# A change to a kernel

A Trainium2 kernel in raw Bass. Each change is traced through the code before it is run; then its result is given, and at the end why.

## The inputs

From the reference program:

~~~python
kernel_name = 'mk_flamingo_gated_d1_seqx_r8_1b50e6'
~~~

The reference program's inputs, by name, type and shape:

~~~text
x: float32 [32, 64, 256]
ctx_2048: float32 [32, 64, 256]
mask_BxSx4224_bf0: bool [32, 64, 528]
g_xattn: float32 [1]
g_ffn: float32 [1]
L0_xattn_wq: float32 [256, 256]
L0_xattn_wk: float32 [256, 256]
L0_xattn_wv: float32 [256, 256]
L0_xattn_wo: float32 [256, 256]
L0_ffn_gate_w: float32 [8, 256]
L0_ffn_expert_fc1: float32 [8, 176, 256]
L0_ffn_expert_fc2: float32 [8, 176, 256]
L0_ffn_expert_proj: float32 [8, 256, 176]
L0_ffn_shared_fc1: float32 [704, 256]
L0_ffn_shared_fc2: float32 [704, 256]
L0_ffn_shared_proj: float32 [256, 704]
L0_ffn_shared_gate_w: float32 [1, 256]
~~~

## The kernel

This version passes the check below. Parts that the changes do not touch are left out, as marked.

~~~python
from contextlib import ExitStack
import concourse.bass as bass
from concourse import mybir
P = 128
N_TOK, D = 2048, 256
KD = D // P
SEQ = 64
CH = 512
N_CH = N_TOK // CH
TPC = CH // P
N_T = N_TOK // P
N_E, TOP = 8, 2
# ... lines 13 to 16 left out
F_S = 704
S_FULL = F_S // P
# ... lines 19 to 29 stand in the diff
SW_W = SFC_W + S_BLK * D
SW_PIECE = SW_W // N_CH
EFC_W = N_E * KD * 2 * F_E
EPJ_W = N_E * 2 * D
E_PER_CH = 5
E_PIECES = 2 * E_PER_CH
E_PIECE = 973
EW_W = E_PIECES * E_PIECE
assert EW_W >= EFC_W + EPJ_W and SW_PIECE * N_CH == SW_W
C_ID = 0
C_HALF = C_ID + P
C_EPS = C_HALF + TPC
# ... lines 42 to 51 stand in the diff
U32 = mybir.dt.uint32
I32 = mybir.dt.int32
ALU = mybir.AluOpType
ACT = mybir.ActivationFunctionType
AX_X = mybir.AxisListType.X
def ds(start, size):
    return slice(start, start + size) if isinstance(start, int) else bass.ds(start, size)
# ... lines 59 to 62 left out
def build(nc, x, ctx_t, wa, sw, ew, rw, gates, consts, rconsts, out):
    with ExitStack() as stack:
        def sb(name, shape, dt):
            return stack.enter_context(nc.sbuf_tensor(name, shape, dt))
        def sem(name):
# ... lines 68 to 74 stand in the diff
        out_c = out.rearrange("(c j p) d -> c p j d", j=TPC, p=P)
        EW = [sb(f"ew_{s}", [P, EW_W], F32R) for s in ("hi", "lo")]
        SW = [sb(f"sw_{s}", [P, SW_W], F32R) for s in ("hi", "lo")]
        XT = [sb(f"xt_{s}", [P, N_CH, KD, CH], F32R) for s in ("hi", "lo")]
# ... lines 79 to 93 left out
        XN = sb("xn2_all", [P, N_T, ROW], F32)
        ST = sb("weight_stage", [P, 2, 1024], F32)
        STF = ST[:].rearrange("p r n -> p (r n)")[:, 0:SW_PIECE]
        WK = sb("work", [P, 6400], F32)
        C = sb("consts_sb", [P, C_W], F32)
        RWF = sb("router_f", [P, KD, RW_COLS], F32)
        G = sb("gates_sb", [P, 2], F32)
        TG = sb("tanh_gates", [P, 2], F32)
# ... lines 102 to 112 stand in the diff
        STH = WK[:, 0:1024].rearrange("p (r n) -> p r n", r=2)
        SHF = WK[:, 1024:2048].rearrange("p (r n) -> p r n", r=2)
        SX2 = WK[:, 2048:3072].rearrange("p (j n) -> p j n", j=TPC)
        EY = WK[:, 3072:4096].rearrange("p (r n) -> p r n", r=4)
        EX = WK[:, 4096:4096 + 4 * ROW].rearrange("p (r n) -> p r n", r=4)
# ... lines 118 to 120 left out
        XNR = XN[:, :, 0:D]
        PAY = sb("payload", [P, TOP, N_T, 2], F32)
        IX = sb("dest_of_slot", [P, SLOT_TILES], U32)
        WS = sb("weight_of_slot", [P, SLOT_TILES], F32)
        st1 = sb("ln1_stats", [P, TPC, 6], F32)
# ... lines 126 to 128 left out
        mv2 = sb("ln2_mean_var", [P, TPC, 2], F32)
        rs2 = sb("ln2_rstd", [P, TPC], F32)
        nmx = sb("neg_max", [P, 2], F32)
# ... lines 132 to 150 stand in the diff
        d_zl = [sem(f"d_zload{c}") for c in range(N_CH)]
        g_pay, g_c1, e_ix = map(sem, ("g_payload", "g_c1", "e_ix"))
        zeroed, tanh_g, rw_hi, rw_lo = map(sem, ("zeroed", "tanh_g", "rw_hi", "rw_lo"))
        wa_hi, wa_lo, sw_hi, sw_lo, ew_hi, ew_lo = map(
            sem, ("wa_hi", "wa_lo", "sw_hi", "sw_lo", "ew_hi", "ew_lo"))
        p_vo, a_wvo, v_wvo = map(sem, ("p_wvo", "a_wvo", "v_wvo"))
        p_xt, p_qk, p_v, p_sc, p_pt, p_av, p_x2t, p_rt, p_lg = map(
            sem, ("p_xt", "p_qk", "p_v", "p_sc", "p_pt", "p_av", "p_x2t", "p_rt", "p_lg"))
        a_xt, a_ct, a_qk, a_v, a_exp, a_pt, a_x2t, a_lg = map(
            sem, ("a_xt", "a_ct", "a_qk", "a_v", "a_exp", "a_pt", "a_x2t", "a_lg"))
        v_st1, v_mv1, v_xn, v_xt, v_qk, v_v, v_mx, v_pt = map(
            sem, ("v_st1", "v_mv1", "v_xn", "v_xt", "v_qk", "v_v", "v_mx", "v_pt"))
# ... lines 163 to 169 stand in the diff
        e_xh, e_th, e_hh, e_y = map(sem, ("e_xh", "e_th", "e_hh", "e_y"))
        e_xl, e_h, e_hl = map(sem, ("e_xl", "e_h", "e_hl"))
        v_c2 = sem("v_c2")
        block = stack.enter_context(nc.Block())
        LAST = N_CH - 1
# ... lines 175 to 182 left out
        def at_least(eng, semaphore, n):
            if n > 0:
                eng.wait_ge(semaphore, n)
        @block.sync
        def _(sp):
            sp.dma_start(XA, x[0]).then_inc(d_x, 16)
            for i in range(2):
                sp.dma_start(ST[:, i, :], wa[:, i * 1024:(i + 1) * 1024]).then_inc(d_wa[i], 16)
            sp.dma_start(CR, ctx_t[0]).then_inc(d_ct, 16)
            sp.dma_start(XB, x[0]).then_inc(d_xb, 16)
            sp.dma_start(RC, rconsts).then_inc(d_rc, 16)
            for c in range(N_CH):
                if c == 0:
                    sp.wait_ge(wa_hi, 4)
# ... lines 197 to 222 stand in the diff
            sp.wait_ge(d_x2, 16 * N_CH)
            def load_residual(s):
                sp.wait_ge(d_z, 16 * s)
                sp.dma_start(SX2, x2_d[s]).then_inc(d_sx2, 16)
# ... lines 227 to 230 left out
            for n in range(E_PIECES):
# ... lines 232 to 250 stand in the diff
            sp.wait_ge(d_z, 16 * PRE)
            for c in range(PRE):
                sp.dma_start(XNR[:, c * TPC:(c + 1) * TPC, :], z_d[c]).then_inc(d_zl[c], 16)
            def e_step(s, u, m):
# ... lines 255 to 261 stand in the diff
                sp.wait_ge(d_ey[r], 16 * len(range(r, SLOT_TILES, 4)))
            for c in range(N_CH):
                for i in range(TOP):
                    sp.dma_start(Y2[i][:, c * TPC:(c + 1) * TPC, :], y2_t[i, c]).then_inc(d_y[i][c], 16)
            for c in range(LAST):
                sp.wait_ge(v_c2, c + 1)
                sp.dma_start(out_c[c], XNR[:, c * TPC:(c + 1) * TPC, :]).then_inc(d_out, 16)
# ... lines 269 to 273 left out
        def _(pe):
# ... lines 275 to 281 left out
            def transposed(src, p, done):
                for j in (2 * p, 2 * p + 1):
                    for k in range(KD):
                        o = k * 2 * P + (j % 2) * P
                        last = nc.tensor.transpose(B[p][:, o:o + P], src[:, j, k * P:(k + 1) * P], ident)
                last.then_inc(done, 1)
# ... lines 288 to 291 left out
            def scores(c, j):
                waits = [(0, a_exp, ring(4 * c, j))]
# ... lines 294 to 299 left out
            def values(c, j):
                waits = [(0, v_v, 4 * c + j - 1)] if j >= 2 else [(0, v_qk, 4 * c + 3 + j)]
# ... lines 302 to 314 left out
            def attend(c, j):
                waits = [(0, a_pt, 4 * c + j + 1), (0, v_x2, 4 * c + j - 1),
# ... lines 317 to 322 stand in the diff
            def second_norm(c):
                pe.wait_ge(v_pt, 4 * c + 4)
                for p in range(2):
# ... lines 326 to 332 stand in the diff
                             [(RW[a][:, k, :], XT[b][:, c, k, :]) for k in range(KD) for a, b in THREE], waits)
                last.then_inc(p_rt, 1)
            def logits(c):
                pe.wait_ge(a_lg, c + 1)
                for j in range(TPC):
# ... lines 338 to 343 stand in the diff
                             [(WA[a][:, 2, k, m * P:(m + 1) * P], WA[b][:, 3, k, :]) for k in range(KD) for a, b in THREE],
# ... lines 345 to 349 left out
            for c in range(N_CH):
                for i in range(4):
                    w, m = i // 2, i % 2
                    waits = [(0, v_qk, 4 * c + i - 1)] if i >= 2 else [(0, v_v, 4 * c)]
                    if i == 0:
                        waits += [(0, a_xt, 2 * c + 2), (1, v_xt, 2 * c + 2)]
                        if c == 0:
                            waits += [(0, wa_hi, 4), (2, wa_lo, 4)]
                    last = chain(B[2 + i % 2][:],
                                 [(WA[a][:, w, k, m * P:(m + 1) * P], XNT[b][:, k, :]) for k in range(KD) for a, b in THREE],
                                 waits)
# ... lines 361 to 366 stand in the diff
                scores(c, 0)
# ... lines 368 to 410 left out
            pe.wait_ge(sw_hi, N_CH)
# ... lines 412 to 430 stand in the diff
                    if n >= 2:
# ... lines 432 to 436 left out
            pe.wait_ge(v_z, 4 * PRE)
# ... lines 438 to 490 left out
        def _(act):
# ... lines 492 to 529 left out
            def second_norm(c):
                for p in range(2):
                    act.wait_ge(p_x2t, 2 * c + p + 1)
# ... lines 533 to 537 left out
                copy(LGT, B[6][0:N_E + 1, :]).then_inc(a_lg, 1)
# ... lines 539 to 544 stand in the diff
                for p in range(2):
# ... lines 546 to 554 left out
                for i in range(4):
                    act.wait_ge(p_qk, 4 * c + i + 1)
                    if i < 2:
                        copy(QT[0][:, i, :], B[2 + i % 2][:], scale=D ** -0.5).then_inc(a_qk, 1)
                    else:
# ... lines 560 to 566 stand in the diff
                probs_hi(c, 0)
                if c > 0:
                    logits(c - 1)
# ... lines 570 to 575 stand in the diff
                v_hi(c, 3)
# ... lines 577 to 585 stand in the diff
                at_least(act, v_h, 6 * s + j - 1)
                nc.scalar.activation(STH[0:rows, j % 2, :], B[pair(s, j)][0:rows, :], ACT.Silu).then_inc(a_th, 1)
                act.wait_ge(v_h, 6 * s + j + 1)
                at_least(act, p_pj, 6 * s + j - 1)
                copy(SH[0][0:rows, j % 2, :], SHF[0:rows, j % 2, :]).then_inc(a_hh, 1)
                if piece:
                    n = s * E_PER_CH + j - 1
                    act.wait_ge(d_ew[n % 2], 16 * (n // 2) + 16)
                    copy(EW[0][:, n * E_PIECE:(n + 1) * E_PIECE], ST[:, n % 2, 0:E_PIECE]).then_inc(ew_hi, 1)
# ... lines 595 to 627 left out
        def _(dve):
            def sub(dst, src, hi):
                return nc.vector.tensor_tensor(dst, src, hi.bitcast(F32), ALU.subtract)
            def ln1_stats(c):
                dve.wait_ge(d_x, c * 16 + 16)
                for j in range(TPC):
                    last = nc.vector.bn_stats(st1[:, j, :], XA[:, j, :])
                last.then_inc(v_st1, 1)
                dve.wait_ge(v_st1, c + 1)
                for j in range(TPC):
                    last = nc.vector.bn_aggr(mv1[:, j, :], st1[:, j, :])
                last.then_inc(v_mv1, 1)
            def ln1_apply(c):
                dve.wait_ge(g_rs1, c + 1)
                for j in range(TPC):
                    nc.vector.tensor_scalar(XA[:, j, :], XA[:, j, :], mv1[:, j, 0:1], rs1[:, j:j + 1],
                                            ALU.subtract, ALU.mult).then_inc(v_xn, 1)
# ... lines 645 to 658 left out
            def residual(c, j):
# ... lines 660 to 665 left out
                nc.vector.scalar_tensor_tensor(out=XB[:, j, :], in0=B[6 + j % 2][:, 0:D],
                                               scalar=rden[:, j:j + 1], in1=XB[:, j, :],
                                               op0=ALU.mult, op1=ALU.add).then_inc(v_x2, 1)
                dve.wait_ge(v_x2, 4 * c + j + 1)
                nc.vector.bn_stats(st2[:, j, :], XB[:, j, :]).then_inc(v_st2, 1)
            def aggregate(c, p):
                dve.wait_ge(v_st2, 4 * c + 2 * p + 2)
                for j in (2 * p, 2 * p + 1):
                    last = nc.vector.bn_aggr(mv2[:, j, :], st2[:, j, :])
# ... lines 675 to 685 stand in the diff
                    dve.wait_ge(a_x2t, 2 * c + p + 1)
                    sub(XT[1][:, c, :, p * 2 * P:(p + 1) * 2 * P], B[p][:].rearrange("p (k n) -> p k n", k=KD),
                        XT[0][:, c, :, p * 2 * P:(p + 1) * 2 * P]).then_inc(v_x2t, 1)
            def logits(c):
# ... lines 690 to 700 stand in the diff
            for n, w in enumerate((2, 3, 0, 1)):
                dve.wait_ge(wa_hi, n + 1)
                src = ST[:, w // 2, (w % 2) * KD * D:(w % 2 + 1) * KD * D].rearrange("p (k n) -> p k n", k=KD)
# ... lines 704 to 710 left out
            for c in range(N_CH):
                for p in range(2):
                    dve.wait_ge(a_xt, 2 * c + p + 1)
                    sub(XNT[1][:, :, p * 2 * P:(p + 1) * 2 * P], B[p][:].rearrange("p (k n) -> p k n", k=KD),
# ... lines 715 to 720 stand in the diff
                    dve.wait_ge(rw_hi, 1)
# ... lines 722 to 733 left out
                if c > 0:
# ... lines 735 to 753 stand in the diff
                residual(c, 1)
# ... lines 755 to 757 left out
                residual(c, 3)
# ... lines 759 to 835 stand in the diff
                t = slice(c * TPC, (c + 1) * TPC)
                nc.vector.tensor_tensor(XNR[:, t, :], XNR[:, t, :], Y2[1][:, t, :], ALU.add).then_inc(v_c2, 1)
            def s_block(s, j):
                rows = P if j < S_FULL else S_REST
                h2 = B[pair(s, j) + 1][0:rows, :] if j < S_FULL else B[pair(s, j)][S_REST:2 * S_REST, :]
                dve.wait_ge(a_th, 6 * s + j + 1)
                at_least(dve, v_hl, 6 * s + j - 1)
                nc.vector.tensor_tensor(SHF[0:rows, j % 2, :], STH[0:rows, j % 2, :], h2, ALU.mult).then_inc(v_h, 1)
                dve.wait_ge(a_hh, 6 * s + j + 1)
                sub(SH[1][0:rows, j % 2, :], SHF[0:rows, j % 2, :], SH[0][0:rows, j % 2, :]).then_inc(v_hl, 1)
# ... lines 846 to 849 left out
            def s_sums(s):
# ... lines 851 to 855 left out
                else:
                    dve.wait_ge(v_c2, N_CH)
                for t in range(TPC):
                    T = s * TPC + t
# ... lines 860 to 874 stand in the diff
                        expert_weights(s * E_PER_CH + j - 1)
            s_sums(PRE - 1)
# ... lines 877 to 910 left out
        def _(pool):
# ... lines 912 to 915 left out
            def rstd1(c):
                pool.wait_ge(v_mv1, c + 1)
                pool.wait_ge(v_xn, 4 * c)
                rstd(mv1, rs1, 0, TPC, g_var1, g_rs1, c + 1)
            def rstd2(c, p):
                pool.wait_ge(v_mv2, 2 * c + p + 1)
                pool.wait_ge(v_xn2, 4 * c)
                rstd(mv2, rs2, 2 * p, 2 * p + 2, g_var2, g_rs2, 2 * c + p + 1)
            def cached_lo(c):
                pool.wait_ge(a_ct, c + 1)
                for k in range(KD):
                    last = nc.gpsimd.tensor_tensor(KC[1][:, k, :, OLD, :], CR[:, k, :].rearrange("p (j n) -> p j n", j=TPC),
# ... lines 928 to 958 stand in the diff
                nc.gpsimd.indirect_dma_start(out=y2_d, out_offset=bass.IndirectOffsetOnAxis(ap=IX[:, n:n + 1], axis=0),
                                             in_=EY[:, n % 4, :], in_offset=None).then_inc(d_ey[n % 4], 16)
            for c in range(N_CH):
                t = slice(c * TPC, (c + 1) * TPC)
                pool.wait_ge(d_zl[c], 16)
                pool.wait_ge(d_y[0][c], 16)
# ... lines 965 to 973 stand in the diff
def layout(inputs):
    import numpy as np
    a = {k: np.asarray(v) for k, v in inputs.items()}
# ... lines 977 to 1001 left out
    ew = np.zeros((P, EW_W), f)
# ... lines 1003 to 1008 left out
    consts[:, C_ID:C_ID + P] = np.eye(P)
    consts[:, C_HALF:C_EPS] = -0.5
    consts[:, C_EPS:C_TOK] = EPS
# ... lines 1012 to 1022 stand in the diff
    import concourse.bacc as bacc
# ... lines 1024 to 1032 left out
~~~

## The check

Each version is built for the chip and then run in the instruction-level simulator with its race detector on. The run must end, and the outputs must be finite and agree with the reference within bounds. A version can fail by a data race, a semaphore race, a deadlock, NaN or inf, wrong values, a read of memory that it has not written, or a refusal by the build. The simulator fills memory that was never written with NaN and refuses most reads of bytes that still belong to an earlier tile. The race detector takes semaphore waits and drains, with what follows from them, as order. Queue order serves between TensorE's matmuls and transposes, except in the row-tile case below; on another engine it does not order a compute instruction's write after an earlier compute instruction's read, whatever the distance. It also counts as data races, when nothing orders them, two engines on one PSUM bank and 32-partition quadrant, reads included; two matmuls from different row tiles of one tiling mode into one bank and quadrant; and two Pool instructions in which different Q7 cores both read or both write the same 16 partitions, the cores being counted from each operand's start partition. A wait on an engine's compute instruction covers its earlier compute instructions. Most reads of SBUF or PSUM bytes last written under another tensor's name are refused, padding included.

## Change 1, to the kernel above

~~~diff
--- before.py
+++ after.py
@@ -19,11 +19,13 @@
 S_REST = F_S - S_FULL * P
 S_BLK = S_FULL + 1
 EPS = 1e-5
-PRE = 3
+PRE = 2
 ROW = 272
 PAD = 1e6
 SLOT_TILES = (N_TOK * TOP + N_E * (P - 1)) // P
 SLOTS = SLOT_TILES * P
+CAP = N_TOK + P
+VOID = N_E * CAP
 WA_W = 4 * KD * D
 SFC_BLKS = 2 * S_FULL + 1
 SFC_W = KD * SFC_BLKS * P
@@ -42,10 +44,15 @@
 C_TOK = C_EPS + TPC
 C_DUM = C_TOK + TOP * N_T
 C_W = C_DUM + SLOT_TILES
-R_IOTA, R_THR, R_SCAN = 0, N_E * N_T, 2 * N_E * N_T
-R_TRI = 3 * N_E * N_T
+R_IOTA = 0
+R_THR = R_IOTA + N_E * TPC
+R_SCAN = R_THR + N_E * N_T
+R_ONES = R_SCAN + N_E * (TPC + 1)
+R_BASE = R_ONES + N_E
+R_TRI = R_BASE + N_E
 R_TILE = R_TRI + 2 * P
-R_W = R_TILE + SLOT_TILES * N_E
+R_ROW = R_TILE + SLOT_TILES * N_E
+R_W = R_ROW + SLOT_TILES
 RW_COLS = 72
 F32 = mybir.dt.float32
 F32R = mybir.dt.float32r
@@ -68,7 +75,7 @@
             return stack.enter_context(nc.semaphore(name))
         x2_d = nc.dram_tensor("x2_d", [N_CH, P, TPC, D], F32, kind="Internal").ap()
         z_d = nc.dram_tensor("z_d", [N_CH, P, TPC, D], F32, kind="Internal").ap()
-        xs_d = nc.dram_tensor("xs_d", [SLOTS, ROW], F32, kind="Internal").ap()
+        xs_d = nc.dram_tensor("xs_d", [VOID + P, ROW], F32, kind="Internal").ap()
         y2_d = nc.dram_tensor("y2_d", [TOP * N_TOK + SLOTS, D], F32, kind="Internal").ap()
         y2_t = y2_d[0:TOP * N_TOK, :].rearrange("(i c j p) d -> i c p j d", i=TOP, c=N_CH, j=TPC)
         out_t = out.rearrange("(t p) d -> t p d", p=P)
@@ -102,11 +109,14 @@
         XA = WK[:, 0:1024].rearrange("p (j n) -> p j n", j=TPC)
         XB = WK[:, 1024:2048].rearrange("p (j n) -> p j n", j=TPC)
         CR = WK[:, 2048:3072].rearrange("p (k n) -> p k n", k=KD)
-        X2N = WK[:, 3072:4096].rearrange("p (j n) -> p j n", j=TPC)
         LGT = WK[0:N_E + 1, 4096:4608]
         PR = WK[:, 4608:5120].rearrange("p (r x s n) -> p r x s n", r=2, x=2, s=2)
-        rt = WK[:, 4096:4864].rearrange("p (i n) -> p i n", i=6)
-        M = WK[:, 4864:5120].rearrange("p (i n) -> p i n", i=TOP)
+        RT = WK[:, 3072:3072 + 9 * N_E * TPC].rearrange("p (i n) -> p i n", i=9)
+        SX = WK[:, 3360:3360 + N_E * (TPC + 1)].rearrange("p (e j) -> p e j", e=N_E)
+        CUM = WK[:, 3400:3400 + N_E * (TPC + 1)].rearrange("p (e j) -> p e j", e=N_E)
+        RS = WK[:, 3440:3504].rearrange("p (i n) -> p i n", i=8)
+        ROWS = WK[0:1, 3504:3696]
+        KEEP = WK[:, 3704:3704 + N_E * (TPC + 1)]
         RC = WK[:, 5120:5120 + R_W]
         V8 = WK[:, 6072:6200].rearrange("p (t e) -> p t e", e=N_E)
         I8 = WK[:, 6200:6328].bitcast(U32).rearrange("p (t e) -> p t e", e=N_E)
@@ -132,19 +142,24 @@
         den = sb("softmax_sum", [P, TPC], F32)
         rden = sb("softmax_scale", [P, TPC], F32)
         LG = sb("logits", [P, N_T, N_E + 1], F32)
-        rsm = sb("route_small", [P, 8, N_T], F32)
+        PADROW = sb("pad_row", [P, ROW], F32)
         POS = sb("slot_of_pair", [P, TOP, N_T], U32)
         GS = sb("shared_gate", [P, N_T], F32)
         EIDF = sb("expert_of_tile_f", [1, SLOT_TILES + 1], F32)
         EID = sb("expert_of_tile", [1, SLOT_TILES + 1], I32)
-        ECMP = ST[0:1, 1, 0:SLOT_TILES * N_E]
+        ROF = sb("row_of_tile_f", [1, SLOT_TILES + 1], F32)
+        ROFI = sb("row_of_tile", [1, SLOT_TILES + 1], I32)
+        ENDI = sb("end_of_expert", [1, N_E], I32)
+        MASK = WK[0:1, 4096:4096 + SLOT_TILES * N_E].rearrange("p (i e) -> p i e", e=N_E)
+        PROD = WK[0:1, 4608:4608 + SLOT_TILES * N_E].rearrange("p (i e) -> p i e", e=N_E)
         B = [stack.enter_context(nc.psum_tensor(f"bank{i}", [P, 512], F32)) for i in range(8)]
         ident = C[:, C_ID:C_ID + P]
         d_const, d_rw, d_x, d_xb, d_ct, d_rc = map(sem, ("d_const", "d_rw", "d_x", "d_xb", "d_ct", "d_rc"))
-        d_sw, d_x2, d_xn = map(sem, ("d_sw", "d_x2", "d_xn"))
+        d_sw, d_x2 = map(sem, ("d_sw", "d_x2"))
         d_wa, d_ew = ([sem(f"d_{n}{i}") for i in range(2)] for n in ("wa", "ew"))
         d_zero, d_sx2, d_z, d_out = map(sem, ("d_zero", "d_sx2", "d_z", "d_out"))
-        d_sc = [sem(f"d_scatter{h}") for h in range(2)]
+        d_sc = [sem(f"d_scatter{c}") for c in range(N_CH)]
+        d_pad = sem("d_pad")
         d_ex = [sem(f"d_ex{i}") for i in range(4)]
         d_ey = [sem(f"d_ey{i}") for i in range(4)]
         d_y = [[sem(f"d_y{i}_{c}") for c in range(N_CH)] for i in range(TOP)]
@@ -163,7 +178,9 @@
         v_rd, v_x2, v_st2, v_mv2, v_xn2, v_x2t, v_lg = map(
             sem, ("v_rd", "v_x2", "v_st2", "v_mv2", "v_xn2", "v_x2t", "v_lg"))
         g_var1, g_rs1, g_var2, g_rs2, g_ct = map(sem, ("g_var1", "g_rs1", "g_var2", "g_rs2", "g_ct"))
-        v_r, a_r, p_r, v_pos, v_eid = map(sem, ("v_route", "a_route", "p_route", "v_pos", "v_eid"))
+        v_keep = sem("v_keep")
+        v_r, v_sh, a_r, a_gs, v_oh, p_r, v_pos, v_eid = map(
+            sem, ("v_route", "v_shift", "a_route", "a_gate", "v_onehot", "p_route", "v_pos", "v_eid"))
         p_fc, p_pj, a_th, a_hh, v_h, v_hl, v_z = map(
             sem, ("p_fc", "p_pj", "a_th", "a_hh", "v_h", "v_hl", "v_z"))
         e_xx, e_fc, e_hx, e_pj = map(sem, ("e_xx", "e_fc", "e_hx", "e_pj"))
@@ -197,26 +214,23 @@
                     sp.wait_ge(wa_lo, 4)
                     sp.dma_start(STF, sw[:, 0:SW_PIECE]).then_inc(d_sw, 16)
                     sp.wait_ge(zeroed, 1)
-                    sp.dma_start(xs_d.rearrange("(n p) d -> p n d", p=P),
-                                 XN[:, N_T - 1:N_T, :].broadcast_to([P, SLOT_TILES, ROW])).then_inc(d_zero, 16)
+                    sp.dma_start(xs_d[VOID:VOID + P, :], PADROW[:]).then_inc(d_zero, 16)
                 if c < LAST:
                     sp.wait_ge(p_xt, 2 * c + 2)
                     sp.dma_start(XA, x[c + 1]).then_inc(d_x, 16)
                     sp.wait_ge(a_ct, c + 1)
                     sp.wait_ge(g_ct, c + 1)
                     sp.dma_start(CR, ctx_t[c + 1]).then_inc(d_ct, 16)
-                sp.wait_ge(v_x2, 4 * c + 4)
-                sp.dma_start(x2_d[c], XB).then_inc(d_x2, 16)
-                sp.wait_ge(v_xn2, 4 * c + 4)
-                if c == LAST:
-                    sp.wait_ge(d_zero, 16)
-                sp.dma_start(XNR[:, c * TPC:(c + 1) * TPC, :], X2N).then_inc(d_xn, 16)
                 if c < LAST:
-                    sp.wait_ge(d_x2, 16 * c + 16)
-                    sp.dma_start(XB, x[c + 1]).then_inc(d_xb, 16)
                     sp.wait_ge(sw_hi, c + 1)
                     sp.wait_ge(sw_lo, c + 1)
                     sp.dma_start(STF, sw[:, (c + 1) * SW_PIECE:(c + 2) * SW_PIECE]).then_inc(d_sw, 16)
+                sp.wait_ge(v_x2, 4 * c + 4)
+                sp.dma_start(x2_d[c], XB).then_inc(d_x2, 16)
+                if c < LAST:
+                    sp.wait_ge(d_x2, 16 * c + 16)
+                    sp.wait_ge(v_xn2, 4 * c + 4)
+                    sp.dma_start(XB, x[c + 1]).then_inc(d_xb, 16)
             sp.wait_ge(sw_hi, N_CH)
             sp.wait_ge(sw_lo, N_CH)
             sp.wait_ge(p_v, N_T)
@@ -232,19 +246,31 @@
                 if n >= 2:
                     sp.wait_ge(ew_hi, n - 1)
                     sp.wait_ge(ew_lo, n - 1)
-                elif n == 1:
+                sp.dma_start(ST[:, n % 2, 0:E_PIECE], ew[:, n * E_PIECE:(n + 1) * E_PIECE]).then_inc(d_ew[n % 2], 16)
+                if n == 5:
                     sp.wait_ge(v_eid, 1)
-                sp.dma_start(ST[:, n % 2, 0:E_PIECE], ew[:, n * E_PIECE:(n + 1) * E_PIECE]).then_inc(d_ew[n % 2], 16)
+                    end = sp.alloc_register("end_of_expert")
+                    for e in range(N_E):
+                        sp.reg_load(end, ENDI[0:1, e:e + 1])
+                        row = sp.snap(end, min_val=0, max_val=VOID - P)
+                        sp.dma_start(xs_d[bass.ds(row, P), :], PADROW[:]).then_inc(d_pad, 16)
                 if n == E_PER_CH + 1:
                     store_sums(0)
                     load_residual(1)
             for c in range(1, PRE - 1):
                 store_sums(c)
                 load_residual(c + 1)
-            for h in range(2):
-                sp.wait_ge(d_sc[h], 16 * N_T)
+            for c in range(N_CH):
+                sp.wait_ge(d_sc[c], 16 * TOP * TPC)
+            sp.wait_ge(d_pad, 16 * N_E)
+            sp.wait_ge(d_zero, 16)
+            first = sp.alloc_register("row_of_tile")
+            def load_tile(i):
+                sp.reg_load(first, ROFI[0:1, i:i + 1])
+                row = sp.snap(first, min_val=0, max_val=VOID)
+                sp.dma_start(EX[:, i % 4, :], xs_d[bass.ds(row, P), :]).then_inc(d_ex[i % 4], 16)
             for i in range(4):
-                sp.dma_start(EX[:, i, :], xs_d[i * P:(i + 1) * P, :]).then_inc(d_ex[i], 16)
+                load_tile(i)
             store_sums(PRE - 1)
             for c in range(PRE, N_CH):
                 sp.dma_start(XNR[:, c * TPC:(c + 1) * TPC, :], x2_d[c]).then_inc(d_zl[c], 16)
@@ -255,7 +281,7 @@
                 if s + 4 < SLOT_TILES:
                     sp.wait_ge(e_xx, s + 1)
                     sp.wait_ge(e_ix, s + 1)
-                    sp.dma_start(EX[:, u, :], xs_d[ds((s + 4) * P, P), :]).then_inc(d_ex[u], 16)
+                    load_tile(s + 4)
             e_steps(e_step)
             sp.wait_ge(e_y, SLOT_TILES)
             for r in range(4):
@@ -317,6 +343,8 @@
                          (1, v_v, 4 * c + j + 1), (2, v_pt, 4 * c + j + 1)]
                 if j < 2 and c > 0:
                     waits = waits + [(0, a_lg, c) if j == 0 else (0, v_lg, c)]
+                if j == 1 and c > 1:
+                    waits = waits + [(0, v_pos, c - 1)]
                 last = chain(B[6 + j % 2][:, 0:D],
                              [(PT[a][:, j % 2, x, :], VO[b][:, j, x, :]) for x in range(2) for a, b in THREE], waits)
                 last.then_inc(p_av, 1)
@@ -326,7 +354,7 @@
                     pe.wait_ge(v_xn2, 4 * c + 2 * p + 2)
                     if c < LAST:
                         pe.wait_ge(v_xt, 2 * (c + 1) + p + 1)
-                    transposed(X2N, p, p_x2t)
+                    transposed(XN[:, c * TPC:(c + 1) * TPC, :], p, p_x2t)
             def router(c):
                 waits = [(0, v_x2t, 2 * c + 2), (0, rw_lo, 1), (0, v_x2, 4 * c + 4)]
                 last = chain(B[6][0:RW_COLS, :],
@@ -338,6 +366,18 @@
                     last = nc.tensor.transpose(B[7][:, j * 16:j * 16 + N_E + 1], LGT[:, j * P:(j + 1) * P],
                                                ident[0:N_E + 1, 0:N_E + 1])
                 last.then_inc(p_lg, 1)
+            def route(c):
+                pe.wait_ge(v_oh, c + 1)
+                pe.wait_ge(d_rc, 16)
+                if c > 0:
+                    pe.wait_ge(v_pos, c)
+                nc.tensor.matmul(B[7][:, D:D + N_E * TPC], RC[:, R_TRI:R_TRI + P], SX[:, :, 1:TPC + 1], start=True, stop=False)
+                last = nc.tensor.matmul(B[7][:, D:D + N_E * TPC], RC[:, R_TRI + P:R_TRI + 2 * P], CUM[:, :, 0:TPC],
+                                        start=False, stop=True)
+                if c == LAST:
+                    last = nc.tensor.matmul(B[7][:, D + N_E * TPC:D + N_E * (TPC + 1)], RC[:, R_TRI + P:R_TRI + 2 * P], CUM[:, :, TPC],
+                                            start=True, stop=True)
+                last.then_inc(p_r, 1)
             pe.wait_ge(wa_hi, 2)
             for m in range(KD):
                 last = chain(B[4][:, m * D:(m + 1) * D],
@@ -361,6 +401,8 @@
                     last.then_inc(p_qk, 1)
                 if c > 0:
                     second_norm(c - 1)
+                    if c > 1:
+                        route(c - 2)
                 elif c == 0:
                     pe.wait_ge(v_wvo, 1)
                     pe.wait_ge(a_wvo, 1)
@@ -412,19 +454,14 @@
             pe.wait_ge(sw_lo, N_CH)
             pe.wait_ge(v_v, 4 * N_CH)
             fc(0, 0)
+            route(LAST - 1)
             second_norm(LAST)
             router(LAST)
             logits(LAST)
             fc(0, 1)
             fc(0, 2)
-            pe.wait_ge(v_lg, N_CH)
-            pe.wait_ge(d_rc, 16)
-            pe.wait_ge(v_r, R_MASK)
-            for i in range(2):
-                last = nc.tensor.matmul(B[7][:, i * P:(i + 1) * P], RC[:, R_TRI + i * P:R_TRI + (i + 1) * P], rt[:, 4, :],
-                                        start=True, stop=True)
-            last.then_inc(p_r, 1)
-            pe.wait_ge(v_r, R_READ)
+            route(LAST)
+            pe.wait_ge(v_keep, 1)
             def blocks(s0, s1, ahead):
                 order = [(s, j) for s in range(s0, s1) for j in range(S_BLK)]
                 for n in range(ahead, len(order) + 2):
@@ -539,6 +576,9 @@
             def shared_hi(c):
                 act.wait_ge(d_sw, 16 * c + 16)
                 copy(SW[0][:, c * SW_PIECE:(c + 1) * SW_PIECE], STF).then_inc(sw_hi, 1)
+            def route_exp(c):
+                act.wait_ge(v_sh, c + 1)
+                nc.scalar.activation(RT[:, 1, :], RT[:, 0, :], ACT.Exp).then_inc(a_r, 1)
             cached_hi(0)
             for c in range(N_CH):
                 act.wait_ge(p_qk, 4 * c)
@@ -560,7 +600,6 @@
                         copy(KC[0][:, i - 2, :, NEW, :], B[2 + i % 2][:].rearrange("p (j n) -> p j n", j=TPC)).then_inc(a_qk, 1)
                 if c > 0:
                     second_norm(c - 1)
-                shared_hi(c)
                 exps(c, 0)
                 exps(c, 1)
                 v_hi(c, 0)
@@ -570,6 +609,9 @@
                 exps(c, 2)
                 v_hi(c, 1)
                 probs_hi(c, 1)
+                if c > 0:
+                    route_exp(c - 1)
+                shared_hi(c)
                 exps(c, 3)
                 v_hi(c, 2)
                 probs_hi(c, 2)
@@ -577,9 +619,9 @@
                 probs_hi(c, 3)
             second_norm(LAST)
             logits(LAST)
-            act.wait_ge(v_r, R_SHIFT)
-            nc.scalar.activation(rt[:, 1, :], rt[:, 0, :], ACT.Exp).then_inc(a_r, 1)
-            nc.scalar.activation(GS[:], LG[:, :, N_E], ACT.Tanh, scale=0.5).then_inc(a_r, 1)
+            route_exp(LAST)
+            act.wait_ge(v_lg, N_CH)
+            nc.scalar.activation(GS[:], LG[:, :, N_E], ACT.Tanh, scale=0.5).then_inc(a_gs, 1)
             def s_block(s, j, piece):
                 rows = P if j < S_FULL else S_REST
                 act.wait_ge(p_fc, 6 * s + j + 1)
@@ -675,11 +717,8 @@
                 last.then_inc(v_mv2, 1)
             def ln2_apply(c, p):
                 dve.wait_ge(g_rs2, 2 * c + p + 1)
-                if p == 0:
-                    dve.wait_ge(p_x2t, 2 * c)
-                    dve.wait_ge(d_xn, 16 * c)
                 for j in (2 * p, 2 * p + 1):
-                    nc.vector.tensor_scalar(X2N[:, j, :], XB[:, j, :], mv2[:, j, 0:1], rs2[:, j:j + 1],
+                    nc.vector.tensor_scalar(XNR[:, c * TPC + j, :], XB[:, j, :], mv2[:, j, 0:1], rs2[:, j:j + 1],
                                             ALU.subtract, ALU.mult).then_inc(v_xn2, 1)
             def second_norm(c):
                 for p in range(2):
@@ -690,11 +729,98 @@
                 dve.wait_ge(p_lg, c + 1)
                 nc.vector.tensor_copy(LG[:, c * TPC:(c + 1) * TPC, :],
                                       B[7][:, 0:TPC * 16].rearrange("p (j n) -> p j n", j=TPC)[:, :, 0:N_E + 1]).then_inc(v_lg, 1)
+            steps = [0]
+            def step(ins):
+                steps[0] += 1
+                ins.then_inc(v_r, 1)
+                dve.wait_ge(v_r, steps[0])
+            NB = N_E * TPC
+            def te(i):
+                return RT[:, i, :].rearrange("p (t e) -> p t e", e=N_E)
+            def et(i):
+                return RT[:, i, :].rearrange("p (e t) -> p e t", e=N_E)
+            def over_e(col):
+                return col.unsqueeze(2).broadcast_to([P, TPC, N_E])
+            def constants(at, n):
+                return RC[:, at:at + N_E * n].rearrange("p (e t) -> p e t", e=N_E)
+            def shifted(c):
+                t = slice(c * TPC, (c + 1) * TPC)
+                dve.wait_ge(v_lg, c + 1)
+                step(nc.vector.reduce_max(RS[:, 0, 0:TPC], LG[:, t, 0:N_E], AX_X))
+                nc.vector.tensor_tensor(te(0), LG[:, t, 0:N_E], over_e(RS[:, 0, 0:TPC]), ALU.subtract).then_inc(v_sh, 1)
+            def two_best(c):
+                dve.wait_ge(a_r, c + 1)
+                step(nc.vector.reduce_sum(RS[:, 1, 0:TPC], te(1), AX_X))
+                step(nc.vector.reciprocal(RS[:, 2, 0:TPC], RS[:, 1, 0:TPC]))
+                step(nc.vector.tensor_tensor(te(2), te(1), over_e(RS[:, 2, 0:TPC]), ALU.mult))
+                for j in range(TPC):
+                    ins = nc.vector.max(V8[:, c * TPC + j, :], te(2)[:, j, :])
+                step(ins)
+                for j in range(TPC):
+                    ins = nc.vector.max_index(I8[:, c * TPC + j, :], V8[:, c * TPC + j, :], te(2)[:, j, :])
+                step(ins)
+                best = RS[:, 3, :].rearrange("p (i t) -> p i t", i=TOP)
+                step(nc.vector.tensor_copy(best, I8[:, c * TPC:(c + 1) * TPC, 0:TOP].rearrange("p t i -> p i t")))
+                if c == 0:
+                    dve.wait_ge(d_rc, 16)
+                for i in range(TOP):
+                    step(nc.vector.tensor_tensor(et(3 + i), constants(R_IOTA, TPC),
+                                                 best[:, i, :].unsqueeze(1).broadcast_to([P, N_E, TPC]), ALU.is_equal))
+                step(nc.vector.tensor_tensor(SX[:, :, 1:TPC + 1], et(3), et(4), ALU.add))
+                nc.vector.tensor_tensor_scan(out=CUM.rearrange("p e j -> p (e j)"), data0=RC[:, R_SCAN:R_SCAN + N_E * (TPC + 1)],
+                                             data1=SX.rearrange("p e j -> p (e j)"), initial=0.0, op0=ALU.mult, op1=ALU.add)\
+                    .then_inc(v_oh, 1)
+            def slots(c):
+                dve.wait_ge(p_r, c + 1)
+                at = B[7][:, D:D + NB].rearrange("p (e t) -> p e t", e=N_E)
+                if c == LAST:
+                    nc.vector.tensor_copy(KEEP, B[7][:, D:D + N_E * (TPC + 1)]).then_inc(v_keep, 1)
+                    dve.wait_ge(v_keep, 1)
+                    at = KEEP[:, 0:NB].rearrange("p (e t) -> p e t", e=N_E)
+                best = RS[:, 3, :].rearrange("p (i t) -> p i t", i=TOP)
+                inside = RS[:, 4, :].rearrange("p (i t) -> p i t", i=TOP)
+                t = slice(c * TPC, (c + 1) * TPC)
+                for i in range(TOP):
+                    step(nc.vector.tensor_tensor(et(5 + i), et(3 + i), at, ALU.mult))
+                    step(nc.vector.reduce_sum(inside[:, i, :], et(5 + i).rearrange("p e t -> p t e"), AX_X))
+                step(nc.vector.tensor_scalar(PAY[:, :, t, 1].rearrange("p i t -> p t i"), V8[:, t, 0:TOP], TG[:, 1:2], None, ALU.mult))
+                step(nc.vector.scalar_tensor_tensor(out=POS[:, :, t], in0=best, scalar=float(CAP), in1=inside,
+                                                    op0=ALU.mult, op1=ALU.add))
+                nc.vector.tensor_copy(SX[:, :, 0], CUM[:, :, TPC]).then_inc(v_pos, 1)
+            def tile_table():
+                n, cum, coef, end = (RS[0:1, i, :] for i in (5, 6, 7, 0))
+                count = KEEP[0:1, NB:NB + N_E]
+                over = et(7)[0:1, :, :]
+                step(nc.vector.tensor_tensor(end, count, RC[0:1, R_BASE:R_BASE + N_E], ALU.add))
+                step(nc.vector.tensor_copy(ENDI[:], end))
+                big = ROWS[:, 0:N_E * N_T].rearrange("p (e t) -> p e t", e=N_E)
+                step(nc.vector.tensor_tensor(big, count.unsqueeze(2).broadcast_to([1, N_E, N_T]),
+                                             RC[0:1, R_THR:R_THR + N_E * N_T].rearrange("p (e t) -> p e t", e=N_E), ALU.is_gt))
+                step(nc.vector.reduce_sum(n, big, AX_X))
+                step(nc.vector.tensor_tensor_scan(out=cum, data0=RC[0:1, R_ONES:R_ONES + N_E], data1=n, initial=0.0,
+                                                  op0=ALU.mult, op1=ALU.add))
+                step(nc.vector.tensor_scalar(coef, n, -float(P), float(CAP), ALU.mult, ALU.add))
+                step(nc.vector.memset(coef[:, N_E - 1:N_E], PAD))
+                step(nc.vector.tensor_tensor(MASK, cum.unsqueeze(1).broadcast_to([1, SLOT_TILES, N_E]),
+                                             RC[0:1, R_TILE:R_TILE + SLOT_TILES * N_E].rearrange("p (i e) -> p i e", e=N_E),
+                                             ALU.is_le))
+                step(nc.vector.reduce_sum(EIDF[:, 0:SLOT_TILES], MASK, AX_X))
+                step(nc.vector.tensor_scalar(EIDF[:, 0:SLOT_TILES], EIDF[:, 0:SLOT_TILES], float(N_E - 1), None, ALU.min))
+                step(nc.vector.tensor_copy(EID[:, 0:SLOT_TILES], EIDF[:, 0:SLOT_TILES]))
+                step(nc.vector.tensor_tensor(PROD, MASK, coef.unsqueeze(1).broadcast_to([1, SLOT_TILES, N_E]), ALU.mult))
+                step(nc.vector.reduce_sum(ROF[:, 0:SLOT_TILES], PROD, AX_X))
+                step(nc.vector.tensor_tensor(ROF[:, 0:SLOT_TILES], ROF[:, 0:SLOT_TILES], RC[0:1, R_ROW:R_ROW + SLOT_TILES], ALU.add))
+                step(nc.vector.tensor_scalar(ROF[:, 0:SLOT_TILES], ROF[:, 0:SLOT_TILES], float(VOID), None, ALU.min))
+                nc.vector.tensor_copy(ROFI[:, 0:SLOT_TILES], ROF[:, 0:SLOT_TILES]).then_inc(v_eid, 1)
+                dve.wait_ge(a_gs, 1)
+                step(nc.vector.tensor_scalar(GS[:], GS[:], 1.0, 0.5, ALU.add, ALU.mult))
+                step(nc.vector.tensor_scalar(GS[:], GS[:], TG[:, 1:2], None, ALU.mult))
             ln1_stats(0)
-            nc.vector.memset(XN[:, N_T - 1, 0:D], 0.0)
-            nc.vector.memset(XN[:, N_T - 1, D:D + 1], PAD)
-            nc.vector.memset(XN[:, N_T - 1, D + 1:ROW], 0.0)
-            nc.vector.memset(XN[:, 0:N_T - 1, D:ROW], 0.0).then_inc(zeroed, 1)
+            nc.vector.memset(PADROW[:, 0:D], 0.0)
+            nc.vector.memset(PADROW[:, D:D + 1], PAD)
+            nc.vector.memset(PADROW[:, D + 1:ROW], 0.0).then_inc(zeroed, 1)
+            nc.vector.memset(XN[:, :, D:ROW], 0.0)
+            nc.vector.memset(SX, 0.0)
             dve.wait_ge(d_const, 16)
             nc.vector.tensor_copy(PAY[:, :, :, 0], C[:, C_TOK:C_TOK + TOP * N_T].rearrange("p (i t) -> p i t", i=TOP))
             nc.vector.memset(WK[:, 4608:5120], 0.0).then_inc(zeroed, 1)
@@ -715,6 +841,8 @@
                         XNT[0][:, :, p * 2 * P:(p + 1) * 2 * P]).then_inc(v_xt, 1)
                     if p == 0 and c > 0:
                         ln2_apply(c - 1, 0)
+                if c > 1:
+                    two_best(c - 2)
                 if c == 0:
                     dve.wait_ge(a_wvo, 1)
                     sub(WVO[1], B[4][:].rearrange("p (k n) -> p k n", k=KD), WVO[0]).then_inc(v_wvo, 1)
@@ -735,19 +863,23 @@
                     second_norm(c - 1)
                 row_max(c, 0)
                 row_max(c, 1)
+                if c < LAST:
+                    ln1_stats(c + 1)
                 v_lo(c, 0)
                 probs_lo(c, 0)
+                if c < LAST:
+                    ln1_apply(c + 1)
                 if c > 0:
                     logits(c - 1)
                 row_max(c, 2)
+                if c > 0:
+                    shifted(c - 1)
+                if c > 1:
+                    slots(c - 2)
                 v_lo(c, 1)
-                if c < LAST:
-                    ln1_stats(c + 1)
                 probs_lo(c, 1)
                 row_max(c, 3)
                 v_lo(c, 2)
-                if c < LAST:
-                    ln1_apply(c + 1)
                 probs_lo(c, 2)
                 residual(c, 0)
                 v_lo(c, 3)
@@ -759,77 +891,11 @@
                 aggregate(c, 1)
             ln2_apply(LAST, 0)
             ln2_apply(LAST, 1)
+            two_best(LAST - 1)
+            slots(LAST - 1)
             second_norm(LAST)
             logits(LAST)
-            steps = [0]
-            def step(ins):
-                steps[0] += 1
-                ins.then_inc(v_r, 1)
-                dve.wait_ge(v_r, steps[0])
-            def te(i):
-                return rt[:, i, :].rearrange("p (t e) -> p t e", e=N_E)
-            def et(i):
-                return rt[:, i, :].rearrange("p (e t) -> p e t", e=N_E)
-            def over_e(col):
-                return col.unsqueeze(2).broadcast_to([P, N_T, N_E])
-            def constants(at):
-                return RC[:, at:at + N_E * N_T].rearrange("p (e t) -> p e t", e=N_E)
-            def top_two():
-                dve.wait_ge(v_lg, N_CH)
-                dve.wait_ge(d_rc, 16)
-                step(nc.vector.reduce_max(rsm[:, 0, :], LG[:, :, 0:N_E], AX_X))
-                step(nc.vector.tensor_tensor(te(0), LG[:, :, 0:N_E], over_e(rsm[:, 0, :]), ALU.subtract))
-                assert steps[0] == R_SHIFT
-                dve.wait_ge(a_r, 1)
-                step(nc.vector.reduce_sum(rsm[:, 1, :], te(1), AX_X))
-                step(nc.vector.reciprocal(rsm[:, 2, :], rsm[:, 1, :]))
-                step(nc.vector.tensor_tensor(te(0), te(1), over_e(rsm[:, 2, :]), ALU.mult))
-                for t in range(N_T):
-                    ins = nc.vector.max(V8[:, t, :], te(0)[:, t, :])
-                step(ins)
-                for t in range(N_T):
-                    ins = nc.vector.max_index(I8[:, t, :], V8[:, t, :], te(0)[:, t, :])
-                step(ins)
-                step(nc.vector.tensor_copy(rsm[:, 3:3 + TOP, :], I8[:, :, 0:TOP].rearrange("p t i -> p i t")))
-                s_block(0, 0)
-                for i in range(TOP):
-                    step(nc.vector.tensor_tensor(M[:, i, :].rearrange("p (e t) -> p e t", e=N_E), constants(R_IOTA),
-                                                 rsm[:, 3 + i, :].unsqueeze(1).broadcast_to([P, N_E, N_T]), ALU.is_equal))
-                step(nc.vector.tensor_tensor(rt[:, 4, :], M[:, 0, :], M[:, 1, :], ALU.add))
-                assert steps[0] == R_MASK
-                dve.wait_ge(p_r, 1)
-                step(nc.vector.tensor_copy(rt[:, 2:4, :].rearrange("p i n -> p (i n)"), B[7][:, 0:2 * P]))
-                assert steps[0] == R_READ
-            def slots():
-                step(nc.vector.tensor_tensor_scan(out=rt[:, 1, :], data0=RC[:, R_SCAN:R_SCAN + N_E * N_T], data1=rt[:, 3, :],
-                                                  initial=0.0, op0=ALU.mult, op1=ALU.add))
-                step(nc.vector.tensor_tensor(rt[:, 2, :], rt[:, 2, :], rt[:, 1, :], ALU.add))
-                step(nc.vector.tensor_tensor(rt[:, 2, :], rt[:, 2, :], rt[:, 3, :], ALU.subtract))
-                step(nc.vector.tensor_tensor(et(3), et(1)[:, :, N_T - 1:N_T].broadcast_to([P, N_E, N_T]),
-                                             constants(R_THR), ALU.is_gt))
-                step(nc.vector.reduce_sum(rsm[:, 5, 0:N_E], et(3), AX_X))
-                step(nc.vector.tensor_tensor_scan(out=rsm[:, 6, 0:N_E], data0=RC[:, R_SCAN + 1:R_SCAN + 1 + N_E],
-                                                  data1=rsm[:, 5, 0:N_E], initial=0.0, op0=ALU.mult, op1=ALU.add))
-                step(nc.vector.tensor_tensor(rsm[:, 7, 0:N_E], rsm[:, 6, 0:N_E], rsm[:, 5, 0:N_E], ALU.subtract))
-                step(nc.vector.tensor_scalar(rsm[:, 7, 0:N_E], rsm[:, 7, 0:N_E], float(P), None, ALU.mult))
-                step(nc.vector.tensor_tensor(et(2), et(2), rsm[:, 7, 0:N_E].unsqueeze(2).broadcast_to([P, N_E, N_T]), ALU.add))
-                for i in range(TOP):
-                    step(nc.vector.tensor_tensor(rt[:, 3, :], M[:, i, :], rt[:, 2, :], ALU.mult))
-                    step(nc.vector.reduce_sum(rsm[:, 3 + i, :], et(3).rearrange("p e t -> p t e"), AX_X))
-                nc.vector.tensor_scalar(PAY[:, :, :, 1].rearrange("p i t -> p t i"), V8[:, :, 0:TOP], TG[:, 1:2], None, ALU.mult)
-                nc.vector.tensor_copy(POS[:], rsm[:, 3:3 + TOP, :]).then_inc(v_pos, 1)
-            def tile_experts():
-                per_tile = ECMP.rearrange("p (i e) -> p i e", e=N_E)
-                dve.wait_ge(sw_hi, N_CH)
-                dve.wait_ge(sw_lo, N_CH)
-                step(nc.vector.tensor_tensor(per_tile, rsm[0:1, 6, 0:N_E].unsqueeze(1).broadcast_to([1, SLOT_TILES, N_E]),
-                                             RC[0:1, R_TILE:R_W].rearrange("p (i e) -> p i e", e=N_E), ALU.is_le))
-                step(nc.vector.reduce_sum(EIDF[:, 0:SLOT_TILES], per_tile, AX_X))
-                step(nc.vector.tensor_scalar(EIDF[:, 0:SLOT_TILES], EIDF[:, 0:SLOT_TILES], float(N_E - 1), None, ALU.min))
-                nc.vector.tensor_copy(EID[:, 0:SLOT_TILES], EIDF[:, 0:SLOT_TILES]).then_inc(v_eid, 1)
-                dve.wait_ge(a_r, 2)
-                step(nc.vector.tensor_scalar(GS[:], GS[:], 1.0, 0.5, ALU.add, ALU.mult))
-                step(nc.vector.tensor_scalar(GS[:], GS[:], TG[:, 1:2], None, ALU.mult))
+            shifted(LAST)
             def combine(c):
                 dve.wait_ge(g_c1, c + 1)
                 dve.wait_ge(d_y[1][c], 16)
@@ -860,15 +926,14 @@
                     z = SX2[:, t, :] if s < PRE else XNR[:, T, :]
                     nc.vector.scalar_tensor_tensor(out=z, in0=B[4 + t][:, 0:D], scalar=GS[:, T:T + 1],
                                                    in1=z, op0=ALU.mult, op1=ALU.add).then_inc(v_z, 1)
-            top_two()
             for s in range(PRE):
                 for j in range(S_BLK):
-                    if (s, j) != (0, 0):
-                        s_block(s, j)
+                    s_block(s, j)
+                    if (s, j) == (0, 0):
+                        two_best(LAST)
                     if (s, j) == (0, 1):
-                        slots()
-                    if (s, j) == (0, 2):
-                        tile_experts()
+                        slots(LAST)
+                        tile_table()
                     if s > 0 and j == 0:
                         s_sums(s - 1)
                     if s < 2 and j > 0:
@@ -928,31 +993,35 @@
                                                    KC[0][:, k, :, OLD, :].bitcast(F32), ALU.subtract)
                 last.then_inc(g_ct, 1)
             pool.wait_ge(d_const, 16)
+            def scatter(c, i):
+                t = slice(c * TPC, (c + 1) * TPC)
+                pool.wait_ge(v_pos, c + 1)
+                at_least(pool, d_sc[c], 16 * TPC * i)
+                nc.gpsimd.tensor_tensor(XN[:, t, D:D + 2], PAY[:, i, t, :], XN[:, t, D + 2:D + 4], ALU.add).then_inc(g_pay, 1)
+                paid[0] += 1
+                pool.wait_ge(g_pay, paid[0])
+                for n in range(c * TPC, (c + 1) * TPC):
+                    nc.gpsimd.indirect_dma_start(out=xs_d, out_offset=bass.IndirectOffsetOnAxis(ap=POS[:, i, n:n + 1], axis=0),
+                                                 in_=XN[:, n, :], in_offset=None).then_inc(d_sc[c], 16)
+            paid = [0]
             rstd1(0)
-            cached_lo(0)
             for c in range(N_CH):
+                cached_lo(c)
+                if c > 2:
+                    scatter(c - 3, 1)
+                if c < LAST:
+                    rstd1(c + 1)
+                if c > 1:
+                    scatter(c - 2, 0)
                 pool.wait_ge(sw_hi, c + 1)
                 nc.gpsimd.tensor_tensor(SW[1][:, c * SW_PIECE:(c + 1) * SW_PIECE], STF,
                                         SW[0][:, c * SW_PIECE:(c + 1) * SW_PIECE].bitcast(F32), ALU.subtract).then_inc(sw_lo, 1)
-                if c < LAST:
-                    rstd1(c + 1)
                 rstd2(c, 0)
                 rstd2(c, 1)
-                if c < LAST:
-                    cached_lo(c + 1)
-            pool.wait_ge(v_pos, 1)
-            pool.wait_ge(d_zero, 16)
-            pool.wait_ge(d_xn, 16 * N_CH)
-            HALF = N_T // 2
-            for i in range(TOP):
-                for h in range(2):
-                    t = slice(h * HALF, (h + 1) * HALF)
-                    at_least(pool, d_sc[h], 16 * HALF * i)
-                    nc.gpsimd.tensor_tensor(XN[:, t, D:D + 2], PAY[:, i, t, :], XN[:, t, D + 2:D + 4], ALU.add).then_inc(g_pay, 1)
-                    pool.wait_ge(g_pay, 2 * i + h + 1)
-                    for n in range(h * HALF, (h + 1) * HALF):
-                        nc.gpsimd.indirect_dma_start(out=xs_d, out_offset=bass.IndirectOffsetOnAxis(ap=POS[:, i, n:n + 1], axis=0),
-                                                     in_=XN[:, n, :], in_offset=None).then_inc(d_sc[h], 16)
+            scatter(LAST - 2, 1)
+            for c in (LAST - 1, LAST):
+                for i in range(TOP):
+                    scatter(c, i)
             for n in range(SLOT_TILES):
                 pool.wait_ge(e_ix, n + 1)
                 pool.wait_ge(e_y, n + 1)
@@ -965,9 +1034,6 @@
                 if PRE <= c < LAST:
                     pool.wait_ge(v_z, 4 * c + 4)
                 nc.gpsimd.tensor_tensor(XNR[:, t, :], XNR[:, t, :], Y2[0][:, t, :], ALU.add).then_inc(g_c1, 1)
-R_SHIFT = 2
-R_MASK = R_SHIFT + 3 + 2 + 1 + TOP + 1
-R_READ = R_MASK + 1
 def own_keys(bank, b):
     rows = bank[b * SEQ:(b + 1) * SEQ, 0:2 * P]
     return rows.rearrange("p (x s n) -> p x s n", x=2, s=2)[:, :, b, :]
@@ -1012,11 +1078,13 @@
     consts[:, C_TOK:C_DUM] = np.arange(TOP * N_T)[None, :] * P + np.arange(P)[:, None]
     consts[:, C_DUM:] = TOP * N_TOK + np.arange(SLOT_TILES)[None, :] * P + np.arange(P)[:, None]
     rconsts = np.ones((P, R_W), f)
-    rconsts[:, R_IOTA:R_THR] = np.repeat(np.arange(N_E), N_T)
+    rconsts[:, R_IOTA:R_THR] = np.repeat(np.arange(N_E), TPC)
     rconsts[:, R_THR:R_SCAN] = np.tile(np.arange(N_T) * P, N_E)
-    rconsts[:, R_SCAN:R_TRI] = np.tile(np.arange(N_T) > 0, N_E)
+    rconsts[:, R_SCAN:R_ONES] = np.tile(np.arange(TPC + 1) > 0, N_E)
+    rconsts[:, R_BASE:R_TRI] = np.arange(N_E) * CAP
     rconsts[:, R_TRI:R_TRI + P] = np.triu(np.ones((P, P)), 1)
-    rconsts[:, R_TILE:] = np.repeat(np.arange(SLOT_TILES), N_E)
+    rconsts[:, R_TILE:R_ROW] = np.repeat(np.arange(SLOT_TILES), N_E)
+    rconsts[:, R_ROW:] = np.arange(SLOT_TILES) * P
     arrays = dict(x=x, ctx_t=ctx_t, wa=wa, sw=sw, ew=ew, rw=rw, gates=gates, consts=consts, rconsts=rconsts)
     return {k: np.ascontiguousarray(v) for k, v in arrays.items()}
 def kernel(**inputs):
~~~

### Trace

1. The hunks in order.
- Constants: `PRE` 3→2, `CAP` = 2176, `VOID` = 17408; new `R_*` offsets; `xs_d` grows to `VOID + P` rows.
- `WK` views: `X2N`, `rt`, `M` go; `RT`, `SX`, `CUM`, `RS`, `ROWS`, `KEEP`, `MASK`, `PROD` come; tensors `PADROW`, `ROF`, `ROFI`, `ENDI`.
- Semaphores: `d_xn` goes; `d_sc[0..3]`, `d_pad`, `v_keep`, `v_sh`, `a_gs`, `v_oh` come.
- SP: only the `VOID` rows are prefilled; the `STF` load moves ahead of the `x2_d` store; eight pad DMAs at `n == 5`; `load_tile` by register.
- PE: `attend` waits `v_pos`; `route(c)` writes `B[7]`; `second_norm` transposes `XN`.
- ACT: `route_exp`; `shared_hi` moves later.
- DVE: `ln2_apply` writes `XNR`; per-chunk `shifted`, `two_best`, `slots`; `tile_table`; `ln1_*` move earlier.
- Pool: `scatter(c, i)` inside the loop; `layout` follows the new offsets.

2. Layout. `SLOT_TILES` = (4096+1016)//128 = 39. `R_THR` 32, `R_SCAN` 160, `R_ONES` 200, `R_BASE` 208, `R_TRI` 216, `R_TILE` 472, `R_ROW` 784, `R_W` 823, so `RC` ends at 5943, below `V8` at 6072. `RT` 3072–3360, `SX` to 3400, `CUM` to 3440, `RS` to 3504, `ROWS` to 3696, `KEEP` 3704–3744: disjoint. `MASK` 4096–4408 lies on `LGT`, `PROD` 4608–4920 on `PR`; `tile_table` follows DVE `logits(LAST)` and the last probabilities. Growth: `PADROW` 1088 B plus 352 B, less 512 B of `rsm`; the total cannot be formed.

3. Who shares `B[7]` with `route(c)`? For c = 0, PE runs it in trip 2 after `second_norm(1)`. Earlier readers in trip 1: DVE `logits(0)` and `residual(1, 1)`, `residual(1, 3)`. `v_oh` 1 comes from `two_best(0)` in DVE trip 2, after all of them, and the wait on it covers DVE's earlier compute instructions. The reader of `route(0)`'s columns is `slots(0)`, behind `p_r` 1. The next PE writers are `logits(1)` and `attend(2, 1)`; the latter waits `v_pos` 1, the last instruction of `slots(0)`.

4. Does PE `logits(1)` collide with `slots(0)`? DVE order in trip 2 is `logits(1)`, `row_max`, `shifted(1)`, `slots(0)`. DVE `logits(1)` waits `p_lg` 2, and the engine wait precedes the reads in `slots(0)`, so the PE write is complete. After the loop, `slots(2)` precedes DVE `second_norm(LAST)`, whose `v_x2t` 8 gates `router(LAST)` and thus `logits(LAST)`. `route(LAST)` is read only through `KEEP`, and `pe.wait_ge(v_keep, 1)` holds later matmuls. The second `start=True` at `LAST` comes after the first group has ended and clears bits only.

5. Is there a cycle? PE `route(0)` needs `two_best(0)`, which needs `a_r` 1 from ACT trip 1, which needs `shifted(0)` in DVE trip 1. `two_best(0)` sits after the `a_xt` waits of trip 2, which the `p_qk` chain of trip 2 needs anyway. `route(LAST - 1)` needs `two_best(2)`, behind `ln2_apply(3, 1)` and Pool `rstd2(3, 1)`. Ahead of that Pool has `scatter(0, 1)`, `scatter(1, 0)` (`v_pos` 2, DVE trip 3) and `sw_hi` 4, which ACT gives before `exps(3, 3)`; SP issues that piece in trip 2. `ln1_apply(c + 1)` needs `rstd1(c + 1)`, behind `cached_lo(c)`, satisfiable earlier. The `x[c + 1]` load waits `p_xt` 2c+2 after SP trip c−1, whose last wait is `v_xn2` 4c from `ln2_apply(c - 1, 1)`; that call is in left-out lines 722–733, ahead of `ln1_stats(c + 1)` by the printed order. SP at `n == 5` waits `v_eid`, given at block (0, 1) before any piece 4 is consumed. No cycle appears in the printed lines.

6. Scratch reuse across chunks. `shifted(1)` writes `RT[0]`, read by `route_exp(0)`: `two_best(0)` waited `a_r` 1 earlier. `route_exp(1)` writes `RT[1]` behind `v_sh` 2, after `two_best(0)` read it. `two_best(1)` writes `SX[:, :, 1:5]` and `CUM`, read by PE `route(0)`: `slots(0)` waited `p_r` 1. `slots(0)` ends with an unstepped copy `SX[:, :, 0]` ← `CUM[:, :, 4]`; `two_best(1)` has stepped instructions before its scan, and the `v_r` wait covers the copy, also in the tail where `two_best(2)` follows. The scan is ordered before that copy through `v_oh` → `p_r`. `memset(SX)` and the `XN` memset are covered by the later `v_xn` and `v_r` waits. `tile_table` writes `RS[0]` as `end`, after stepped work. Each pair has a wait.

7. `POS` and `PAY` slices are per chunk, and `scatter` waits `v_pos` c+1. `scatter(c, 1)` rewrites `XN[:, t, D:D + 2]` behind `d_sc[c]` 64, the full count of four DMAs, and the next four are issued after that wait. SP waits 128 per chunk. Later overwrites of `XNR` from `x2_d[2]`, `x2_d[3]` and `z_d` follow those waits.

8. Values. The scan resets at column 0 of each expert and carries `SX[:, e, 0]`, the per-partition total of earlier chunks. Strict upper triangle on the masks plus ones on `CUM[:, :, 0:4]` gives the rank within the expert. A tile i of expert e starts at 128·i + Σ(CAP − 128·n) over earlier experts = e·CAP + 128·(i − cum). Unused tiles pick up `PAD` and clamp to `VOID`. The largest `end` is 7·2176 + 2048 = 17280 = `VOID - P`. Every row read is scattered or padded, since ⌈count/128⌉·128 ≤ count + 128. A `uint32` output on `scalar_tensor_tensor` is new; the Trainium skill does not say whether the builder accepts it.

9. Are the pad DMAs ordered with the scatters? Both write `xs_d`: SP at `n == 5` after `v_eid` 1, Pool in `scatter(c, i)` after `v_pos` c+1. Neither waits for the other; `d_sc` and `d_pad` meet only before `load_tile`. The rows are disjoint: [e·CAP, e·CAP + count) against [e·CAP + count, +128). By actual addresses no byte is shared. A detector that charges an indirect scatter with the whole of `xs_d` would flag it, but the passing kernel has sixteen scatters in flight on `xs_d` at once, which such a charge would also flag. This stays the weakest point.

10. Register reuse: `reg_load`, `snap`, `dma_start` repeat on one register, 8 and 39 times, in SP program order; `ENDI` and `ROFI` are covered by `v_eid` 1. Whether each `snap` costs a register is builder behaviour not printed.

11. Moved `shared_hi` and `PRE`. `STF` is refilled behind `sw_hi` and `sw_lo` c+1, unchanged. The new scratch at 3072–3744 overlaps `EY`, written behind `d_ex` loads that follow `v_eid` and all `d_sc`. `PROD` and `MASK` overlap `EX`, loaded after `v_eid`. With `PRE` = 2, `load_residual(1)` follows `store_sums(0)`, and Pool's `PRE <= c < LAST` covers chunk 2; the handling of chunks 2 and 3 in lines 438–490 and 877–910 is left out.

12. Forecast. No printed line gives a certain fault. The riskiest new access is the pad write beside the scatters into `xs_d`, closed by `end = count + R_BASE`, which keeps the rows disjoint, and by `sp.wait_ge(d_pad, 16 * N_E)` before the reads. Possible failures, in rank: a race there, a build refusal over registers or the `uint32` output, a fault in left-out `PRE` code. A pass is expected.

Verdict before the run: it passes the check (chance of passing: 60 in 100).

### Result

The version passed the check. It also gave the right result on a Trainium2 chip.

## Why change 1 passed

A near version failed with a data race:

~~~text
RaceCondition: Single-core race (core 0)
WRITE(work) without proper synchronization with prior op READ(work) which is DVE instruction #74, but this WRITE is only synchronized with DVE instructions through #69. The current op is SDMA packets on HWDGE queue of SP (qSPDynamicHW) engines 0,1,2,3,4,5,6,7,8,9,10,11,12,13,14,15 (#11 on engine 0).
[cut]
~~~

From that version to this one (the hunks that bear on the fault; 7 others are left out):

~~~diff
--- before.py
+++ after.py
@@ -220,12 +222,14 @@
                     sp.wait_ge(g_ct, c + 1)
                     sp.dma_start(CR, ctx_t[c + 1]).then_inc(d_ct, 16)
+                if c < LAST:
+                    sp.wait_ge(sw_hi, c + 1)
+                    sp.wait_ge(sw_lo, c + 1)
+                    sp.dma_start(STF, sw[:, (c + 1) * SW_PIECE:(c + 2) * SW_PIECE]).then_inc(d_sw, 16)
                 sp.wait_ge(v_x2, 4 * c + 4)
                 sp.dma_start(x2_d[c], XB).then_inc(d_x2, 16)
                 if c < LAST:
                     sp.wait_ge(d_x2, 16 * c + 16)
+                    sp.wait_ge(v_xn2, 4 * c + 4)
                     sp.dma_start(XB, x[c + 1]).then_inc(d_xb, 16)
-                    sp.wait_ge(sw_hi, c + 1)
-                    sp.wait_ge(sw_lo, c + 1)
-                    sp.dma_start(STF, sw[:, (c + 1) * SW_PIECE:(c + 2) * SW_PIECE]).then_inc(d_sw, 16)
             sp.wait_ge(sw_hi, N_CH)
             sp.wait_ge(sw_lo, N_CH)
~~~

The exposed spot is the refill `sp.dma_start(XB, x[c + 1])`. `XB` is `WK[:, 1024:2048]` in `work`, and DVE still reads it after the last `v_x2` increment: in `bn_stats(st2[:, j, :], XB[:, j, :])` and in `ln2_apply`, which runs in the next trip.

In the original kernel `sp.wait_ge(v_xn2, 4 * c + 4)` stood before the `X2N` copy and so also guarded the refill. The change deletes that copy but keeps the wait, now directly before the refill. Each `ln2_apply` instruction adds 1, so 4c + 4 means all four tiles of chunk c have been read.

The near version lacked this line. It had only `v_x2` 4c + 4 and `d_x2`, and `d_x2` covers just the store's read. Its message shows an SP DMA writing `work`, ordered through DVE #69 while #74 reads. Counted from 0, and provided the left-out hunks add or remove no SP DMA, the SP queue of that version puts the refill with `x[1]` at 11, which matches "#11". The reader is likely `ln2_apply(0, 0)`; the message does not name it.

The deciding rule is the check's: a wait on an engine's compute instruction covers that instruction and its earlier compute instructions, not later ones. The Trainium skill, "Trainium Architecture — The Big Picture", states that engines synchronize only through semaphores. The near version on a chip: not run.

The trace in hindsight. Steps 3 to 9 carried the forecast by closing the `B[7]`, scratch and `xs_d` risks, but the trace missed the place where the near version broke. Step 1 notes that `X2N` and `d_xn` go, but its SP list omits the removed copy and the moved `v_xn2` wait. Step 5 cites that wait only in the search for a cycle, and the `XB` refill was never tested against `ln2_apply`.

Step 12 ranked the pad writes as riskiest; the check accepted them. The build accepted the `uint32` output of step 8 and the register reuse of step 10. Steps 5 and 11 rested on left-out lines (the place of `ln2_apply(c - 1, 1)`, the `PRE` code), and step 10 left builder behaviour open.

To carry over. When a DMA is deleted from an issuing queue, check which later DMAs on that queue relied on the waits in front of it. For each buffer refill, find the last engine read of the old contents and the semaphore count that covers it.
